# A change to a kernel

A Trainium2 kernel in raw Bass. Each change is traced through the code before it is run; then its result is given, and at the end why.

## The inputs

From the reference program:

~~~python
kernel_name = 'mk_seq_preln_d2_jaxref_r4_95ff60'
~~~

The reference program's inputs, by name, type and shape:

~~~text
L0_attn_x: float32 [4, 1024, 256]
L0_attn_Wq: float32 [512, 256]
L0_attn_Wkv_down: float32 [64, 256]
L0_attn_Wk_up: float32 [512, 64]
L0_attn_Wv_up: float32 [512, 64]
L0_attn_Wo: float32 [256, 512]
L0_ffn_w1_w: float32 [1024, 256]
L0_ffn_w1_s: float32 [1024]
L0_ffn_w2_w: float32 [1024, 256]
L0_ffn_w2_s: float32 [1024]
L0_ffn_h1_w: float32 [1024, 1024]
L0_ffn_h1_s: float32 [1024]
L0_ffn_h2_w: float32 [1024, 1024]
L0_ffn_h2_s: float32 [1024]
L0_ffn_w3_w: float32 [256, 1024]
L0_ffn_w3_s: float32 [256]
L1_attn_wq: float32 [256, 256]
L1_attn_wk: float32 [256, 256]
L1_attn_wv: float32 [256, 256]
L1_attn_wo: float32 [256, 256]
L1_ffn_w_gate: int32 [768, 256]
L1_ffn_w_up: int32 [768, 256]
L1_ffn_w_down: int32 [256, 768]
~~~

## The kernel

This version passes the check below. Parts that the changes do not touch are left out, as marked.

~~~python
from contextlib import ExitStack
import numpy as np
import concourse.bass as bass
from concourse import mybir
F32 = mybir.dt.float32
F32R = mybir.dt.float32r
I32 = mybir.dt.int32
ALU = mybir.AluOpType
ACT = mybir.ActivationFunctionType
AX = mybir.AxisListType
B, T, D = 4, 1024, 256
NT = T // 128
# ... lines 13 to 17 left out
    def sb(self, name, shape, dt=F32):
        return self.ctx.enter_context(self.nc.sbuf_tensor(f"{self.tag}_{name}", shape, dt))
    def ps(self, name, shape):
        return self.ctx.enter_context(self.nc.psum_tensor(f"{self.tag}_{name}", shape, F32))
    def sem(self, name):
        self.sems.append(self.nc.alloc_semaphore(f"s_{self.tag}_{name}"))
        return self.sems[-1]
# ... lines 25 to 30 left out
        self.eng, self.passed = eng, {}
    def wait_ge(self, sem, value):
        if self.passed.get(sem, 0) < value:
            self.passed[sem] = value
            self.eng.wait_ge(sem, value)
    def wait_free(self, ring, key):
        for sem, value in ring.freed(key):
            self.wait_ge(sem, value)
class Ring:
    def __init__(self, place, name, n, order, double=()):
        self.n, self.at, self.full_at, self.freed_by = n, {}, {}, {}
# ... lines 42 to 44 left out
        for key in order:
            first, width = place_at % n, 2 if key[0] in double else 1
# ... lines 47 to 55 left out
    def slot(self, key):
        return self.at[key]
    def full(self, key):
        return self.full_sems[self.at[key]]
    def free(self, key):
        return self.free_sems[self.at[key]]
    def filled(self, key):
        return self.full(key), self.full_at[key]
    def emptied(self, key):
        return self.free(key), self.full_at[key]
    def freed(self, key):
        return [self.emptied(k) for k in self.freed_by[key]]
def f32(ap):
    return ap.bitcast(F32)
def mm(pe, out, lhsT, rhs, start=True, stop=True):
    return pe.eng.matmul(out, lhsT, rhs, start=start, stop=stop, skip_group_check=True)
def products(pe, out, terms):
    for i, (w, x) in enumerate(terms):
        ins = mm(pe, out, w, x, i == 0, i == len(terms) - 1)
# ... lines 75 to 77 left out
class Norm:
    def __init__(self, p, n, banks, ring):
        self.n, self.banks, self.ring = n, banks, ring
        self.halves = n // 4
        self.x = p.sb("ln_x", [128, n, D])
        self.stat = p.sb("ln_stat", [128, n, 6])
# ... lines 84 to 102 stand in the diff
        dve.wait_ge(self.s_stat, self.n * i + hi)
        for t in range(lo, hi):
            dve.eng.bn_aggr(self.mv[:, t, :], self.stat[:, t, :]).then_inc(self.s_aggr)
    def eps(self, dve, i):
        dve.wait_ge(self.s_aggr, self.n * (i + 1))
        dve.wait_ge(self.s_pow, i)
# ... lines 109 to 111 left out
    def power(self, pool, i):
        pool.wait_ge(self.s_half, 1)
        pool.wait_ge(self.s_ve, i + 1)
        pool.wait_ge(self.s_scaled, self.n * i)
        pool.eng.tensor_tensor(self.rstd[:, :], self.ve[:, :], self.minus_half[:, :], ALU.pow).then_inc(self.s_pow)
    def scale(self, dve, i, lo, hi):
        dve.wait_ge(self.s_pow, i + 1)
# ... lines 119 to 124 stand in the diff
        pe.wait_free(self.ring, key)
        pe.wait_ge(self.s_scaled, self.n * i + 4 * half + 4)
        for k in range(4):
            ins = pe.eng.transpose(bank[:, 128 * k:128 * k + 128], self.x[:, 4 * half + k, 128 * f:128 * f + 128], ident)
        ins.then_inc(self.ring.full(key))
# ... lines 130 to 133 left out
        key = ("turn", i, f, half)
# ... lines 135 to 138 left out
    def turn_dve(self, dve, i, f, half):
        key = ("turn", i, f, half)
        cols = slice(512 * half, 512 * half + 512)
        dve.wait_ge(self.s_hi, self.turns(i, f, half))
        dve.eng.tensor_tensor(self.lo[:, f, cols], self.banks[self.ring.slot(key)][:, :], f32(self.hi[:, f, cols]),
                              ALU.subtract).then_inc(self.ring.free(key))
def attention_a(nc, x_in, x_out, weights, c_ident, scratch):
    NH, NG, NP, AHEAD = 2, 4, 6, 6
    SCALE = 64 ** -0.5
    UB = 2 * NG
    NU = B * UB
# ... lines 150 to 161 stand in the diff
    def latent_at(u, j):
        return u // UB + 1 if u // UB + 1 < B and (u % UB, j) == (6, 0) else None
# ... lines 164 to 183 stand in the diff
            n = 2 * (m + AHEAD)
            out += [("max", n), ("max", n + 1)] if n < STEPS else []
            out += [("out", *pending)] if pending else []
            pending = out_at(u, j)
            out += [("q", query_at(u, j))] if query_at(u, j) else []
            out += [("latent", latent_at(u, j), half) for half in range(2)] if latent_at(u, j) else []
# ... lines 190 to 197 stand in the diff
        psS = [p.ps(f"S{i}", [128, 2, 512]) for i in range(2)]
        psO = p.ps("O", [128, 512])
        psX = p.ps("X", [128, 3, 512])
        X = Ring(p, "x", 3, x_order(), double=("max",))
        norm = Norm(p, NT, [psX[:, i, :] for i in range(3)], X)
        Kh, Kl = [[p.sb(f"K{j}{i}", [128, T], F32R) for i in range(2)] for j in "hl"]
        Qh, Ql = [[p.sb(f"Q{j}{i}", [128, 512], F32R) for i in range(3)] for j in "hl"]
        M = [p.sb(f"M{i}", [128, 512], F32R) for i in range(3)]
        spread = p.sb("spread", [128, 128], F32R)
        ones = p.sb("ones", [128, 64])
        V = [p.sb(f"V{i}", [128, NT, 64]) for i in range(2)]
        P = [p.sb(f"P{i}", [128, NH, 512]) for i in range(NP)]
        wkd = [p.sb(f"wkd{i}", [128, 2, 128], F32R) for i in range(2)]
        wq = [p.sb(f"wq{i}", [128, 2, 512], F32R) for i in range(2)]
# ... lines 212 to 220 stand in the diff
        xres = [p.sb(f"xres{i}", [128, 256]) for i in range(4)]
        s_ident, s_identr, s_fill = p.sem("ident"), p.sem("identr"), p.sem("fill")
        s_raw = [p.sem(f"raw{i}") for i in range(4)]
        s_prod, s_whi, s_wlo = p.sem("prod"), p.sem("whi"), p.sem("wlo")
        s_lathi, s_qhi, s_max = p.sem("lathi"), p.sem("qhi"), p.sem("max")
# ... lines 226 to 240 stand in the diff
            b, r = divmod(u, UB)
            return b, r // 2, r % 2
# ... lines 243 to 275 stand in the diff
                sp.wait_ge(*X.emptied(("sums", u)))
                sp.wait_ge(s_rout, 16 * u)
                for h in range(NH):
                    sp.eng.dma_start(rcol[64 * h:64 * h + 64, :], total[64 * h:64 * h + 1, :]).then_inc(s_total, 16)
            def move_inverse(u):
                sp.wait_ge(s_rcol, u + 1)
                if u >= 2:
                    sp.wait_ge(s_rinv[u % 2], 32 * (u // 2))
                    sp.wait_ge(s_on, u - 1)
                sp.eng.dma_start(scratch[u % 2].rearrange("h (p c) -> (h p) c", c=8), rcol[:, :]).then_inc(s_rout, 16)
                sp.wait_ge(s_rout, 16 * (u + 1))
                for h in range(NH):
                    sp.eng.dma_start(rinv[u % 2][64 * h:64 * h + 64, :], scratch[u % 2][h].partition_broadcast(64)).then_inc(s_rinv[u % 2], 16)
# ... lines 289 to 293 left out
            def store(b, t):
                i = out_index(b, t)
                sp.wait_ge(*X.emptied(("out", b, t)))
# ... lines 297 to 304 stand in the diff
                    load_residual(*out_at(u, j))
                if rows_at(u, j):
# ... lines 307 to 319 stand in the diff
                    load_residual(b, t + 4)
            for i in range(4):
                sp.wait_ge(s_store[i], 16 * B * NT // 4)
        def scalar(eng):
            act = Engine(eng)
            def latent_high(b, half):
                key, cols = ("latent", b, half), slice(512 * half, 512 * half + 512)
# ... lines 327 to 333 stand in the diff
                key = ("q", u)
# ... lines 335 to 341 stand in the diff
                act.wait_ge(*X.filled(key))
                if b >= 2:
                    act.wait_ge(s_pv, NT * UB * (b - 1))
                act.eng.activation(V[b % 2][:, :, :], bank(key).rearrange("p (t n) -> p t n", t=NT), ACT.Copy).then_inc(X.free(key))
            def keep_rows(u):
# ... lines 347 to 350 left out
                act.eng.activation(mrow[u % 2][:, :], bank(key)[0:NH * 4, 0:128], ACT.Copy).then_inc(X.free(key))
            def exponent(n):
                act.wait_ge(s_scores, n + 1)
                if n >= NP:
# ... lines 355 to 361 stand in the diff
                b, g, half = unit(u)
                act.wait_ge(s_pv, NT * (u + 1))
                if b >= 2:
                    act.wait_ge(s_oh, out_index(b - 2, 4 * half + 3) + 1)
                    act.wait_ge(s_ol, out_index(b - 2, 4 * half + 3) + 1)
                act.eng.activation(ON[b % 2][:, g, 512 * half:512 * half + 512], psO[:, :], ACT.Copy).then_inc(s_os)
            def keep_sums(u):
                key = ("sums", u)
                act.wait_ge(*X.filled(key))
                act.wait_ge(s_total, 32 * u)
                act.eng.activation(total[:, :], bank(key), ACT.Copy).then_inc(X.free(key))
            def out_high(b, t):
                i = out_index(b, t)
                act.wait_ge(*scaled(b, t))
                if i >= 2:
                    act.wait_ge(*X.filled(("out", *divmod(i - 2, NT))))
# ... lines 378 to 390 stand in the diff
                latent_high(0, half)
# ... lines 392 to 404 stand in the diff
                    keep_out(u - 1)
# ... lines 406 to 413 left out
                    keep_rows(rows_at(u, j))
# ... lines 415 to 429 stand in the diff
            dve.eng.memset(ones[:, :], 1.0).then_inc(s_fill)
            dve.eng.memset(f32(spread[:, :]), 0.0).then_inc(s_fill)
            for i in range(3):
                dve.eng.memset(f32(M[i][:, :]), 0.0).then_inc(s_fill)
            dve.wait_ge(s_fill, 2)
# ... lines 435 to 446 stand in the diff
                dve.eng.tensor_tensor(Kl[b % 2][:, cols], bank(key), f32(Kh[b % 2][:, cols]), ALU.subtract).then_inc(X.free(key))
            def query_low(u):
                key = ("q", u)
                dve.wait_ge(s_qhi, u + 1)
                dve.eng.tensor_tensor(Ql[u % 3][:, :], bank(key), f32(Qh[u % 3][:, :]), ALU.subtract).then_inc(X.free(key))
# ... lines 452 to 484 stand in the diff
            def invert(u):
                dve.wait_ge(s_total, 32 * (u + 1))
                dve.eng.reciprocal(rcol[:, :], rcol[:, :]).then_inc(s_rcol)
            def out_low(b, t):
                cols = slice(128 * t, 128 * t + 128)
                dve.wait_ge(s_oh, out_index(b, t) + 1)
                dve.eng.tensor_tensor(osp[t % 2][1][:, :, :], ON[b % 2][:, :, cols], f32(osp[t % 2][0][:, :, :]), ALU.subtract).then_inc(s_old)
            def residual(b, t):
                key, i = ("out", b, t), out_index(b, t)
# ... lines 494 to 500 stand in the diff
            for i in range(2):
                for k in range(2):
                    dve.wait_ge(s_whi, 2 + 2 * i + k)
                    to, hi = [w[:, k, :].rearrange("p (g i n) -> p g i n", g=NG, i=2)[:, :, i, :] for w in (wq[1], f32(wq[0]))]
                    dve.eng.tensor_tensor(to, psS[i][:, k, 0:256].rearrange("p (g n) -> p g n", g=NG), hi, ALU.subtract).then_inc(s_wlo)
            for i in range(4):
                norm.turn_dve(dve, 0, i % 2, i // 2)
            for half in range(2):
# ... lines 509 to 519 stand in the diff
            for m, (u, j) in enumerate(turns()):
                for n in (2 * (m + AHEAD), 2 * (m + AHEAD) + 1):
                    if n < STEPS:
# ... lines 523 to 530 left out
                        latent_low(latent_at(u, j), half)
# ... lines 532 to 551 stand in the diff
            norm.fill(pool)
            norm.power(pool, 0)
            def scale_out(u):
                b, g, half = unit(u)
                to = ON[b % 2][:, g, 512 * half:512 * half + 512]
                pool.wait_ge(s_os, u + 1)
                pool.wait_ge(s_rinv[u % 2], 32 * (u // 2 + 1))
# ... lines 559 to 574 stand in the diff
            def out_low(b, t):
                cols = slice(128 * t, 128 * t + 128)
# ... lines 577 to 595 stand in the diff
                key, cols = ("latent", b, half), slice(512 * half, 512 * half + 512)
                pe.wait_free(X, key)
                norm.parts_ready(pe, b, half)
                terms = [x for f in range(2) for x in hilo((wkd[0][:, f, :], wkd[1][:, f, :]), (norm.hi[:, f, cols], norm.lo[:, f, cols]))]
                products(pe, bank(key), terms).then_inc(X.full(key))
            def query(u):
                b, g, half = unit(u)
                key, cols, m = ("q", u), slice(512 * half, 512 * half + 512), slice(128 * g, 128 * g + 128)
                pe.wait_free(X, key)
                norm.parts_ready(pe, b, half)
                terms = [x for f in range(2) for x in hilo((wq[0][:, f, m], wq[1][:, f, m]), (norm.hi[:, f, cols], norm.lo[:, f, cols]))]
                products(pe, bank(key), terms).then_inc(X.full(key))
            def values(b):
# ... lines 609 to 612 left out
                for t in range(NT):
                    terms = [(k[b % 2][0:64, 128 * t:128 * t + 128], identr[0:64, 0:64]) for k in (Kh, Kl)]
                    ins = products(pe, bank(key)[:, 64 * t:64 * t + 64], terms)
                ins.then_inc(X.full(key))
            def maxima(n):
                u, key = n // NT, ("max", n)
                q, kh = divmod(n % NT, 2)
                kt = Kh[u // UB % 2]
# ... lines 621 to 635 stand in the diff
                b, cols = u // UB, slice(128 * t, 128 * t + 128)
                pe.wait_ge(*X.emptied(("q", u)))
                for half in range(2):
                    pe.wait_ge(*X.emptied(("latent", b, half)))
                pe.wait_ge(s_rows[u % 3], 32 * (u // 3 + 1))
                pe.wait_ge(s_exp, n - 1)
                terms = ((Kh[b % 2], cols, Qh[u % 3]), (Kh[b % 2], cols, Ql[u % 3]), (Kl[b % 2], cols, Qh[u % 3]), (spread, slice(0, 128), M[u % 3]))
                for i, (w, c, x) in enumerate(terms):
                    for h in range(NH):
                        rows = slice(64 * h, 64 * h + 64)
                        ins = mm(pe, psS[n % 2][:, h, :], w[rows, c], x[rows, :], i == 0, i == 3)
                ins.then_inc(s_scores)
            def weigh(n):
# ... lines 649 to 652 left out
                if t == 0:
                    pe.wait_ge(s_os, u)
                for h in range(NH):
                    ins = mm(pe, psO[64 * h:64 * h + 64, :], V[b % 2][:, t, :], P[n % NP][:, h, :], t == 0, t == NT - 1)
                ins.then_inc(s_pv)
# ... lines 658 to 666 stand in the diff
                pe.wait_free(X, key)
                pe.wait_ge(s_oh, out_index(b, t) + 1)
                pe.wait_ge(*low_done(b, t))
# ... lines 670 to 681 stand in the diff
                norm.turn_pe(pe, 0, i % 2, i // 2, ident[:, :])
            pe.wait_ge(s_wlo, 1)
            for half in range(2):
                latent(0, half)
            pe.wait_ge(s_wlo, 5)
            for u in range(2):
# ... lines 688 to 705 stand in the diff
                if ahead < STEPS:
# ... lines 707 to 709 left out
                if ahead < STEPS:
# ... lines 711 to 725 left out
                        norm.turn_pe(pe, turn_at(u, j)[0], f, turn_at(u, j)[1], ident[:, :])
# ... lines 727 to 740 stand in the diff
            block.scalar(scalar)
# ... lines 742 to 754 left out
        ins = mm(pe, out, w[0][i], xs[1][i], False, i == n - 1)
    return ins
def ffn_b(nc, x_in, x_out, weights, c_ident):
# ... lines 758 to 774 left out
    with ExitStack() as ctx:
# ... lines 776 to 779 left out
        norm = Norm(p, 4, banks, R)
# ... lines 781 to 789 left out
        s_const, s_raw, s_raw3 = p.sem("const"), p.sem("raw"), p.sem("raw3")
        s_raw_h = {n: [p.sem(f"{n}{c}") for c in range(8)] for n in ("h1_w", "h2_w")}
        s_whi, s_wlo = p.sem("whi"), p.sem("wlo")
        s_hi, s_lo = p.sem("hi"), p.sem("lo")
# ... lines 794 to 834 left out
            def store(block):
                sp.wait_ge(*R.emptied(("back", block, 3)))
                sp.eng.dma_start(tokens(x_out, block), xres[:, :, :]).then_inc(s_store, 16)
# ... lines 838 to 1105 left out
        norm = Norm(p, 4, banks, R)
# ... lines 1107 to 1114 left out
        s_ident, s_raw, s_cast = p.sem("ident"), [p.sem(f"raw{i}") for i in range(3)], p.sem("cast")
        s_whi, s_wlo, s_low = p.sem("whi"), p.sem("wlo"), p.sem("low")
        s_hi, s_lo = p.sem("hi"), p.sem("lo")
# ... lines 1118 to 1124 left out
            def store(block):
                sp.wait_ge(*R.emptied(("down", block, 3)))
                sp.eng.dma_start(tokens(x_out, block), xres[block % 2][:, :, :]).then_inc(s_store[block % 2], 16)
# ... lines 1128 to 1301 left out
def attention_c(nc, x_in, x_out, weights, c_ident, c_rope, scratch):
    NH, NG, NP, LEAD = 4, 4, 2, 10
    SCALE = 16 ** -0.5
    UB = 2 * NG
    NU = B * UB
    STEPS = NU * NT
    OUT_AT = (0, 3, 5, 8, 11, 13, 16, 18)
    TAIL = [(B - 1, t) for t in range(2, NT)]
# ... lines 1310 to 1313 left out
    def norm_at(u, t):
        b, r = divmod(u, UB)
        return (b + 1, t) if b + 1 < B and r == 1 and t < 5 else None
# ... lines 1317 to 1332 left out
    def out_at(u, t):
        b, n = u // UB - 1, 8 * (u % UB) + t
        if b >= 0 and n in OUT_AT:
            return b, OUT_AT.index(n)
        return (B - 1, (t - 5) // 2) if u == NU - 1 and t in (5, 7) else None
# ... lines 1338 to 1341 left out
    EARLY = [(0, 0, what, half) for what in "kq" for half in range(2)]
# ... lines 1343 to 1373 left out
        psS = [p.ps(f"S{i}", [128, 2, 512]) for i in range(2)]
        psO = p.ps("O", [128, 512])
        psX = [p.ps(f"X{i}", [128, 512]) for i in range(3)]
        X = Ring(p, "x", 3, x_order())
        norm = Norm(p, NT, psX, X)
        KT = [p.sb(f"K{i}", [128, NH, T], F32R) for i in range(2)]
        QT = [p.sb(f"Q{i}", [128, NH, 512], F32R) for i in range(3)]
        P = [p.sb(f"P{i}", [128, NH, 512]) for i in range(NP)]
# ... lines 1382 to 1387 left out
        mraw = [p.sb(f"mraw{i}", [128, NH * 8]) for i in range(2)]
        m1 = p.sb("m1", [128, NH, 4])
# ... lines 1390 to 1392 left out
        rinv = p.sb("rinv", [128, 4, NH])
# ... lines 1394 to 1396 left out
        s_ident, s_identr, s_fill, s_ones = p.sem("ident"), p.sem("identr"), p.sem("fill"), p.sem("ones")
        s_raw, s_rope = [p.sem(f"raw{i}") for i in range(4)], p.sem("rope")
        s_whi, s_wlo = p.sem("whi"), p.sem("wlo")
# ... lines 1400 to 1402 left out
        s_max = p.sem("max")
        s_rows = [p.sem(f"rows{i}") for i in range(3)]
        s_scores, s_exp, s_pv, s_os = p.sem("scores"), p.sem("exp"), p.sem("pv"), p.sem("os")
        s_rinv, s_oh = p.sem("rinv"), p.sem("oh")
        s_xres, s_store = [p.sem(f"xres{i}") for i in range(4)], [p.sem(f"store{i}") for i in range(4)]
        names = ("q", "k", "v", "wo")
        flat = P[0][:, :, :].rearrange("p a n -> p (a n)")
# ... lines 1410 to 1423 left out
        def out_index(b, t):
            return NT * b + t
# ... lines 1426 to 1472 left out
            def store(b, t):
                i = out_index(b, t)
                sp.wait_ge(*X.emptied(("out", b, t)))
                sp.eng.dma_start(x_tiles(x_out, b)[:, t, :], xres[i % 4][:, :]).then_inc(s_store[i % 4], 16)
# ... lines 1477 to 1553 left out
            def out_high(b, t):
                key, i = ("back", b, t), out_index(b, t)
                act.wait_ge(*X.filled(key))
                if i >= 2:
                    act.wait_ge(*X.filled(("out", *divmod(i - 2, NT))))
                src = psX[X.slot(key)][:, 0:256].rearrange("p (f n) -> p f n", f=2)
                act.eng.activation(osp[t % 2][0][:, :, :], src, ACT.Copy).then_inc(s_oh)
# ... lines 1561 to 1643 left out
            def out_low(b, t):
                key = ("back", b, t)
                src = psX[X.slot(key)][:, 0:256].rearrange("p (f n) -> p f n", f=2)
                dve.wait_ge(s_oh, out_index(b, t) + 1)
                dve.eng.tensor_tensor(osp[t % 2][1][:, :, :], src, f32(osp[t % 2][0][:, :, :]), ALU.subtract).then_inc(X.free(key))
            def residual(b, t):
                key, i = ("out", b, t), out_index(b, t)
                dve.wait_ge(*X.filled(key))
                dve.wait_ge(s_xres[i % 4], 16 * (i // 4 + 1))
                dve.eng.tensor_tensor(xres[i % 4][:, :], psX[X.slot(key)][:, 0:256], xres[i % 4][:, :], ALU.add).then_inc(X.free(key))
# ... lines 1654 to 1781 left out
            def project_out(b, t):
                key, (oh, ol), wo = ("out", b, t), osp[t % 2], wr["wo"]
                pe.wait_free(X, key)
                pe.wait_ge(*X.emptied(("back", b, t)))
                terms = [x for f in range(2) for x in ((oh[:, f, :], wo[0][:, f, :]), (ol[:, f, :], wo[0][:, f, :]), (oh[:, f, :], wo[1][:, f, :]))]
                products(pe, psX[X.slot(key)][:, 0:256], terms).then_inc(X.full(key))
# ... lines 1788 to 1849 left out
    sums = [nc.dram_tensor(f"sums{i}", [2, 512], F32, kind="Internal").ap() for i in range(2)]
# ... lines 1851 to 1885 left out
    ins = {n: nc.dram_tensor(f"in_{n}", a.shape, mybir.dt.from_np(a.dtype), kind="ExternalInput").ap() for n, a in arrays.items()}
# ... lines 1887 to 1890 left out
~~~

## The check

Each version is built for the chip and then run in the instruction-level simulator with its race detector on. The run must end, and the outputs must be finite and agree with the reference within bounds. A version can fail by a data race, a semaphore race, a deadlock, NaN or inf, wrong values, a read of memory that it has not written, or a refusal by the build. The simulator fills memory that was never written with NaN and refuses most reads of bytes that still belong to an earlier tile.

## Change 1, to the kernel above

~~~diff
--- before.py
+++ after.py
@@ -84,19 +84,23 @@
         self.mv = p.sb("ln_mv", [128, n, 2])
         self.ve = p.sb("ln_ve", [128, n])
         self.rstd = p.sb("ln_rstd", [128, n])
+        self.shift = p.sb("ln_shift", [128, n])
         self.minus_half = p.sb("ln_minus_half", [128, n])
         self.hi = p.sb("ln_hi", [128, 2, n * 128], F32R)
         self.lo = p.sb("ln_lo", [128, 2, n * 128], F32R)
-        self.s_x, self.s_stat, self.s_aggr = p.sem("ln_x"), p.sem("ln_stat"), p.sem("ln_aggr")
+        self.s_x, self.s_stat, self.s_aggr = [p.sem(f"ln_x{j}") for j in range(self.halves)], p.sem("ln_stat"), p.sem("ln_aggr")
         self.s_ve, self.s_half, self.s_pow = p.sem("ln_ve"), p.sem("ln_half"), p.sem("ln_pow")
+        self.s_shift = p.sem("ln_shift")
         self.s_scaled, self.s_hi = p.sem("ln_scaled"), p.sem("ln_hi")
     def load(self, sp, i, src):
         for half in range(self.halves if i else 0):
             for f in range(2):
                 sp.wait_ge(*self.ring.filled(("turn", i - 1, f, half)))
-        sp.eng.dma_start(self.x[:, :, :], src).then_inc(self.s_x, 16)
+        for j in range(self.halves):
+            sp.eng.dma_start(self.x[:, 4 * j:4 * j + 4, :], src[:, 4 * j:4 * j + 4, :]).then_inc(self.s_x[j], 16)
     def stats(self, dve, i, lo, hi):
-        dve.wait_ge(self.s_x, 16 * (i + 1))
+        for j in range(lo // 4, (hi - 1) // 4 + 1):
+            dve.wait_ge(self.s_x[j], 16 * (i + 1))
         dve.wait_ge(self.s_scaled, self.n * i)
         for t in range(lo, hi):
             dve.eng.bn_stats(self.stat[:, t, :], self.x[:, t, :]).then_inc(self.s_stat)
@@ -119,6 +123,15 @@
         for t in range(lo, hi):
             dve.eng.tensor_scalar(self.x[:, t, :], self.x[:, t, :], self.mv[:, t, 0:1], self.rstd[:, t:t + 1],
                                   ALU.subtract, ALU.mult).then_inc(self.s_scaled)
+    def offset(self, dve, i):
+        dve.wait_ge(self.s_pow, i + 1)
+        dve.wait_ge(self.s_scaled, self.n * i)
+        dve.eng.scalar_tensor_tensor(self.shift[:, :], self.mv[:, :, 0], -1.0, self.rstd[:, :], ALU.mult, ALU.mult).then_inc(self.s_shift)
+    def scale_act(self, act, i, lo, hi):
+        act.wait_ge(self.s_shift, i + 1)
+        for t in range(lo, hi):
+            act.eng.activation(self.x[:, t, :], self.x[:, t, :], ACT.Identity, bias=self.shift[:, t:t + 1],
+                               scale=self.rstd[:, t:t + 1]).then_inc(self.s_scaled)
     def turn_pe(self, pe, i, f, half, ident):
         key = ("turn", i, f, half)
         bank = self.banks[self.ring.slot(key)]
@@ -150,12 +163,14 @@
     STEPS = NU * NT
     PAIRS = STEPS // 2
     TAIL = [(B - 1, t) for t in range(NT)]
+    EARLY = 8
     def load_at(u, j):
         b, r = divmod(u, UB)
         return b + 1 if b + 1 < B and (r, j) == (1, 0) else None
     def norm_at(u, j):
-        b, n = u // UB, 4 * (u % UB) + j - 16
-        return (b + 1, n) if b + 1 < B and 0 <= n < 5 else None
+        b, n = u // UB, 4 * (u % UB) + j
+        at = (13, 14, 17, 18, 19, 20, 21)
+        return (b + 1, at.index(n)) if b + 1 < B and n in at else None
     def turn_at(u, j):
         b, n = u // UB, 4 * (u % UB) + j - 22
         return (b + 1, n) if b + 1 < B and 0 <= n < 2 else None
@@ -164,20 +179,22 @@
     def values_at(u, j):
         return u // UB + 1 if u // UB + 1 < B and (u % UB, j) == (6, 2) else None
     def query_at(u, j):
-        return u + 2 if j == 1 and u + 2 < NU else None
+        return u + 2 if j == 0 and u + 2 < NU else None
     def rows_at(u, j):
         return u + 1 if j == 2 and u + 1 < NU else None
     def sums_at(u, j):
-        return u - 1 if j == 2 and u else None
+        return u - 1 if j == 1 and u else None
+    def way_at(u, j):
+        return u - 1 if j == 3 and 1 <= u < 5 else None
     def out_at(u, j):
-        return divmod(u - UB, NT) if j == 2 and u >= UB else None
+        return divmod(u - UB, NT) if j == 1 and u >= UB else None
     def turns():
         return [divmod(m, 4) for m in range(PAIRS)]
     def x_order():
         out = [("turn", 0, i % 2, i // 2) for i in range(4)] + [("latent", 0, half) for half in range(2)]
         out += [("q", u) for u in range(2)] + [("values", 0)]
         for n in range(2 * AHEAD):
-            out += [("max", n)]
+            out += [("max", n)] if early_banks(n) is None else []
             out += [("rows", 0)] if n == NT - 1 else []
         pending = None
         for m, (u, j) in enumerate(turns()):
@@ -190,8 +207,11 @@
             out += [("values", values_at(u, j))] if values_at(u, j) else []
             out += [("rows", rows_at(u, j))] if rows_at(u, j) else []
             out += [("turn", turn_at(u, j)[0], f, turn_at(u, j)[1]) for f in range(2)] if turn_at(u, j) else []
+            out += [("way", way_at(u, j))] if way_at(u, j) is not None else []
             out += [("sums", sums_at(u, j))] if sums_at(u, j) is not None else []
-        return out + [("out", b, t) for b, t in TAIL[:2]] + [("sums", NU - 1)] + [("out", b, t) for b, t in TAIL[2:]]
+        return out + [("sums", NU - 1)] + [("out", b, t) for b, t in TAIL]
+    def early_banks(n):
+        return n % 3 - 1 if n < 2 * AHEAD and n % 3 else None
     with ExitStack() as ctx:
         p = Place(nc, ctx, "a")
         ident, identr = p.sb("ident", [128, 128]), p.sb("identr", [128, 128], F32R)
@@ -212,9 +232,10 @@
         wo = [p.sb(f"wo{i}", [128, NG, 256], F32R) for i in range(2)]
         accd, accp = [p.sb(f"accd{i}", [128, NH, 512]) for i in range(2)], p.sb("accp", [128, NH, 512])
         mraw = [p.sb(f"mraw{i}", [128, NT, NH]) for i in range(2)]
-        m1, mneg = p.sb("m1", [128, NH, 4]), p.sb("mneg", [128, NH, 4], F32R)
+        mneg = p.sb("mneg", [128, NH, 4], F32R)
         mrow = [p.sb(f"mrow{i}", [NH * 4, 128], F32R) for i in range(2)]
         total, rcol = p.sb("total", [128, 512]), p.sb("rcol", [128, 8])
+        wraw = p.sb("wraw", [128, NG, 320])
         rinv = [p.sb(f"rinv{i}", [128, 512]) for i in range(2)]
         ON = [p.sb(f"ON{i}", [128, NG, T]) for i in range(2)]
         osp = [[p.sb(f"osp{i}{j}", [128, NG, 128], F32R) for j in "hl"] for i in range(2)]
@@ -226,15 +247,16 @@
         s_rows = [p.sem(f"rows{i}") for i in range(3)]
         s_scores, s_exp, s_pv, s_os = p.sem("scores"), p.sem("exp"), p.sem("pv"), p.sem("os")
         s_addd, s_addp = p.sem("addd"), p.sem("addp")
-        s_total, s_rcol, s_rout = p.sem("total"), p.sem("rcol"), p.sem("rout")
+        s_total, s_rcol, s_rout, s_last = p.sem("total"), p.sem("rcol"), p.sem("rout"), p.sem("last")
+        s_early, s_taken, s_way = p.sem("early"), p.sem("taken"), p.sem("way")
         s_rinv = [p.sem(f"rinv{i}") for i in range(2)]
         s_on, s_oh, s_ol, s_old = p.sem("on"), p.sem("oh"), p.sem("ol"), p.sem("old")
         s_xres, s_store = [p.sem(f"xres{i}") for i in range(4)], [p.sem(f"store{i}") for i in range(4)]
-        flat = [P[i][:, :, :].rearrange("p a n -> p (a n)") for i in range(4)]
+        flat = [P[i][:, :, :].rearrange("p a n -> p (a n)") for i in range(3)]
         raw_q = flat[0].rearrange("p (g n) -> p g n", g=NG)
-        raw_o = flat[1].rearrange("p (g n) -> p g n", g=NG)
-        raw_kv = flat[2][:, 0:512].rearrange("p (w g n) -> p w g n", w=2, g=NG)
-        raw_d = flat[3][:, 0:256].rearrange("p (k n) -> p k n", k=2)
+        raw_k = flat[1][:, 0:256].rearrange("p (g n) -> p g n", g=NG)
+        raw_d = flat[2][:, 0:256].rearrange("p (k n) -> p k n", k=2)
+        raw_v, raw_o = wraw[:, :, 0:64], wraw[:, :, 64:320]
         def x_tiles(ap, b):
             return ap[b].rearrange("(t p) d -> p t d", p=128)
         def unit(u):
@@ -243,33 +265,35 @@
         def bank(key):
             return psX[:, X.slot(key), :]
         def max_bank(n, h):
+            if early_banks(n) is not None:
+                return psS[early_banks(n)][:, h, :]
             return psX[:, (X.slot(("max", n)) + h) % 3, :]
         def p_freed_by_adds(n):
             u, t = divmod(n, NT)
-            if t in (0, 1, 4):
-                return s_addd, 2 * u + (2 if t == 4 else 1)
-            return s_addp, 5 * u + {2: 1, 3: 1, 5: 2, 6: 3, 7: 4}[t]
+            if t in (4, 5, 7):
+                return s_addd, 2 * u + (2 if t == 7 else 1)
+            return s_addp, 5 * u + {0: 1, 1: 1, 2: 2, 3: 3, 6: 4}[t]
         def out_index(b, t):
             return NT * b + t
         def scaled(b, t):
-            return s_on, UB * b + 7 + t // 4
+            return s_on, UB * b + 7 + (t - 3 if b == B - 1 and t >= 4 else t // 4)
         def low_done(b, t):
-            return (s_old, t + 1) if b == B - 1 else (s_ol, out_index(b, t) + 1)
+            return (s_old, t - 3) if b == B - 1 and t >= 4 else (s_ol, out_index(b, t) + 1)
         def sync(eng):
             sp = Engine(eng)
             norm.load(sp, 0, x_tiles(x_in, 0))
             sp.eng.dma_start(ident[:, :], c_ident).then_inc(s_ident, 16)
             sp.eng.dma_start(raw_q, weights["Wq"].rearrange("(g p) n -> p g n", p=128)).then_inc(s_raw[0], 16)
-            for i, n in enumerate(("Wk_up", "Wv_up")):
-                sp.eng.dma_start(raw_kv[:, i, :, :], weights[n].rearrange("(g p) n -> p g n", p=128)).then_inc(s_raw[2], 16)
+            sp.eng.dma_start(raw_k, weights["Wk_up"].rearrange("(g p) n -> p g n", p=128)).then_inc(s_raw[1], 16)
             for i in range(2):
-                sp.eng.dma_start(raw_d[:, :, 64 * i:64 * i + 64], weights["Wkv_down"].rearrange("(k p) n -> p k n", p=128)).then_inc(s_raw[3], 16)
-            sp.eng.dma_start(raw_o, weights["Wo"].rearrange("(g p) n -> p g n", p=128)).then_inc(s_raw[1], 16)
+                sp.eng.dma_start(raw_d[:, :, 64 * i:64 * i + 64], weights["Wkv_down"].rearrange("(k p) n -> p k n", p=128)).then_inc(s_raw[2], 16)
+            sp.eng.dma_start(raw_v, weights["Wv_up"].rearrange("(g p) n -> p g n", p=128)).then_inc(s_raw[3], 16)
+            sp.eng.dma_start(raw_o, weights["Wo"].rearrange("(g p) n -> p g n", p=128)).then_inc(s_raw[3], 16)
             def move_rows(u):
                 sp.wait_ge(*X.emptied(("rows", u)))
                 sp.wait_ge(s_scores, NT * (u - 2))
                 if u < 3:
-                    sp.wait_ge(s_fill, 5)
+                    sp.wait_ge(s_fill, 7)
                 for h in range(NH):
                     sp.eng.dma_start(f32(M[u % 3][64 * h:64 * h + 1, :]), f32(mrow[u % 2][4 * h:4 * h + 4, :])).then_inc(s_rows[u % 3], 16)
             def move_sums(u):
@@ -297,8 +321,8 @@
                 sp.eng.dma_start(x_tiles(x_out, b)[:, t, :], xres[i % 4][:, :]).then_inc(s_store[i % 4], 16)
             move_rows(0)
             for m, (u, j) in enumerate(turns()):
-                if j == 0 and u > UB:
-                    store(*divmod(u - 1 - UB, NT))
+                if j == 3 and u >= UB:
+                    store(*divmod(u - UB, NT))
                 if load_at(u, j):
                     norm.load(sp, load_at(u, j), x_tiles(x_in, load_at(u, j)))
                 if out_at(u, j):
@@ -307,13 +331,10 @@
                     move_rows(rows_at(u, j))
                 if sums_at(u, j) is not None:
                     move_sums(sums_at(u, j))
-                if j == 3 and u:
+                if j == 2 and u:
                     move_inverse(u - 1)
-            store(B - 2, NT - 1)
             for b, t in TAIL[:4]:
                 load_residual(b, t)
-            move_sums(NU - 1)
-            move_inverse(NU - 1)
             for i, (b, t) in enumerate(TAIL):
                 store(b, t)
                 if i < 4:
@@ -327,7 +348,6 @@
                 act.wait_ge(*X.filled(key))
                 if b >= 2:
                     act.wait_ge(s_scores, NT * UB * (b - 1))
-                    act.wait_ge(*X.filled(("max", NT * UB * (b - 1) - 1)))
                     act.wait_ge(*X.filled(("values", b - 2)))
                 act.eng.activation(Kh[b % 2][:, cols], bank(key), ACT.Copy).then_inc(s_lathi)
             def query_high(u):
@@ -335,7 +355,6 @@
                 act.wait_ge(*X.filled(key))
                 if u >= 3:
                     act.wait_ge(s_scores, NT * (u - 2))
-                    act.wait_ge(*X.filled(("max", NT * (u - 2) - 1)))
                 act.eng.activation(Qh[u % 3][:, :], bank(key), ACT.Copy).then_inc(s_qhi)
             def keep_values(b):
                 key = ("values", b)
@@ -355,7 +374,7 @@
                     act.wait_ge(s_pv, n - NP + 1)
                     act.wait_ge(*p_freed_by_adds(n - NP))
                 elif n == 0:
-                    act.wait_ge(s_prod, 2)
+                    act.wait_ge(s_prod, 1)
                     act.wait_ge(s_wlo, 5)
                 act.eng.activation(P[n % NP][:, :, :], psS[n % 2][:, :, :], ACT.Exp, scale=SCALE).then_inc(s_exp)
             def keep_out(u):
@@ -378,13 +397,14 @@
                 act.eng.activation(osp[t % 2][0][:, :, :], ON[b % 2][:, :, 128 * t:128 * t + 128], ACT.Copy).then_inc(s_oh)
             act.wait_ge(s_ident, 16)
             act.eng.activation(identr[:, :], ident[:, :], ACT.Copy).then_inc(s_identr)
-            act.wait_ge(s_raw[3], 32)
+            act.wait_ge(s_raw[2], 32)
             act.eng.activation(wkd[0][:, :, :], raw_d, ACT.Copy).then_inc(s_whi)
             act.wait_ge(s_prod, 1)
             for i in range(2):
                 for k in range(2):
                     to = wq[0][:, k, :].rearrange("p (g i n) -> p g i n", g=NG, i=2)[:, :, i, :]
                     act.eng.activation(to, psS[i][:, k, 0:256].rearrange("p (g n) -> p g n", g=NG), ACT.Copy).then_inc(s_whi)
+            norm.scale_act(act, 0, 0, NT)
             for i in range(4):
                 norm.turn_act(act, 0, i % 2, i // 2)
             for half in range(2):
@@ -392,13 +412,14 @@
             for u in range(2):
                 query_high(u)
             keep_values(0)
-            act.wait_ge(s_prod, 2)
-            for i in range(2):
-                rows = slice(64 * i, 64 * i + 64)
-                to = wo[0][rows, :, :].rearrange("p (k g) n -> p k (g n)", k=2)
-                act.eng.activation(to, psS[i][rows, :, :], ACT.Copy).then_inc(s_whi)
+            def way_high(i):
+                rows, g = slice(64 * (i % 2), 64 * (i % 2) + 64), slice(2 * (i // 2), 2 * (i // 2) + 2)
+                act.wait_ge(*X.filled(("way", i)))
+                act.eng.activation(wo[0][rows, g, :], bank(("way", i))[rows, :].rearrange("p (g n) -> p g n", g=2), ACT.Copy).then_inc(s_way)
             keep_rows(0)
             for m, (u, j) in enumerate(turns()):
+                if out_at(u, j):
+                    out_high(*out_at(u, j))
                 for n in (2 * m, 2 * m + 1):
                     exponent(n)
                 if j == 0 and u:
@@ -415,15 +436,15 @@
                 if turn_at(u, j):
                     for f in range(2):
                         norm.turn_act(act, turn_at(u, j)[0], f, turn_at(u, j)[1])
+                if way_at(u, j) is not None:
+                    way_high(way_at(u, j))
                 if sums_at(u, j) is not None:
                     keep_sums(sums_at(u, j))
-                if out_at(u, j):
-                    out_high(*out_at(u, j))
+                if norm_at(u, j) and norm_at(u, j)[1] >= 5:
+                    half = norm_at(u, j)[1] - 5
+                    norm.scale_act(act, norm_at(u, j)[0], 4 * half, 4 * half + 4)
             keep_out(NU - 1)
-            for b, t in TAIL[:2]:
-                out_high(b, t)
-            keep_sums(NU - 1)
-            for b, t in TAIL[2:]:
+            for b, t in TAIL:
                 out_high(b, t)
         def vector(eng):
             dve = Engine(eng)
@@ -435,12 +456,12 @@
             for h in range(NH):
                 dve.eng.memset(f32(spread[64 * h:64 * h + 1, :]), 1.0).then_inc(s_fill)
             def norm_step(b, i):
-                if i < 2:
-                    norm.stats(dve, b, 4 * i, 4 * i + 4)
-                elif i == 2:
+                if i < 4:
+                    norm.stats(dve, b, 2 * i, 2 * i + 2)
+                elif i == 4:
                     norm.eps(dve, b)
-                else:
-                    norm.scale(dve, b, 4 * (i - 3), 4 * (i - 3) + 4)
+                elif i == 5:
+                    norm.offset(dve, b)
             def latent_low(b, half):
                 key, cols = ("latent", b, half), slice(512 * half, 512 * half + 512)
                 dve.wait_ge(s_lathi, 2 * b + half + 1)
@@ -452,33 +473,37 @@
             def reduce(n):
                 u, t, key = n // NT, n % NT, ("max", n)
                 if t == 0 and u >= 2:
-                    dve.wait_ge(s_max, 2 * (u - 2) + 1)
-                dve.wait_ge(*X.filled(key))
-                first = X.slot(key)
-                if first < 2:
-                    dve.eng.tensor_reduce(mraw[u % 2][:, t, :], psX[:, first:first + 2, :], AX.X, ALU.max).then_inc(X.free(key))
+                    dve.wait_ge(s_max, u - 1)
+                if early_banks(n) is not None:
+                    dve.wait_ge(s_early, 2 * (n // 3) + n % 3)
+                    dve.eng.tensor_reduce(mraw[u % 2][:, t, :], psS[early_banks(n)][:, :, :], AX.X, ALU.max).then_inc(s_taken)
                 else:
-                    dve.eng.tensor_reduce(mraw[u % 2][:, t, 0:1], max_bank(n, 0), AX.X, ALU.max)
-                    dve.eng.tensor_reduce(mraw[u % 2][:, t, 1:2], max_bank(n, 1), AX.X, ALU.max).then_inc(X.free(key))
+                    dve.wait_ge(*X.filled(key))
+                    first = X.slot(key)
+                    if first < 2:
+                        dve.eng.tensor_reduce(mraw[u % 2][:, t, :], psX[:, first:first + 2, :], AX.X, ALU.max).then_inc(X.free(key))
+                    else:
+                        dve.eng.tensor_reduce(mraw[u % 2][:, t, 0:1], max_bank(n, 0), AX.X, ALU.max)
+                        dve.eng.tensor_reduce(mraw[u % 2][:, t, 1:2], max_bank(n, 1), AX.X, ALU.max).then_inc(X.free(key))
                 if t == NT - 1:
                     halves = mraw[u % 2][:, :, :].rearrange("p (q k) h -> p h q k", k=2)
-                    for k in range(3):
-                        dve.wait_ge(*X.emptied(("max", n - 2 + k)))
-                    dve.wait_ge(s_max, 2 * u)
-                    dve.eng.tensor_tensor(m1[:, :, :], halves[:, :, :, 0], halves[:, :, :, 1], ALU.max).then_inc(s_max)
-                    dve.wait_ge(s_max, 2 * u + 1)
+                    for k in range(n - 2, n + 1):
+                        if early_banks(k) is None:
+                            dve.wait_ge(*X.emptied(("max", k)))
+                        else:
+                            dve.wait_ge(s_taken, 2 * (k // 3) + k % 3)
                     if u:
                         dve.wait_ge(*X.filled(("rows", u - 1)))
-                    dve.eng.tensor_scalar(mneg[:, :, :], m1[:, :, :], -1.0, None, ALU.mult).then_inc(s_max)
+                    dve.eng.tensor_reduce(mneg[:, :, :], halves, AX.X, ALU.max, negate=True).then_inc(s_max)
             def add(n):
                 u, t = divmod(n, NT)
                 acc = accd[u % 2]
-                if t == 1:
+                if t == 5:
                     dve.wait_ge(s_exp, n + 1)
                     if u >= 2:
                         dve.wait_ge(*X.filled(("sums", u - 2)))
                     dve.eng.tensor_tensor(acc[:, :, :], P[(n - 1) % NP][:, :, :], P[n % NP][:, :, :], ALU.add).then_inc(s_addd)
-                elif t == 4:
+                elif t == 7:
                     dve.wait_ge(s_exp, n + 1)
                     dve.wait_ge(s_addd, 2 * u + 1)
                     dve.eng.tensor_tensor(acc[:, :, :], acc[:, :, :], P[n % NP][:, :, :], ALU.add).then_inc(s_addd)
@@ -494,7 +519,7 @@
                 dve.wait_ge(*X.filled(key))
                 dve.wait_ge(s_xres[i % 4], 16 * (i // 4 + 1))
                 dve.eng.tensor_tensor(xres[i % 4][:, :], bank(key)[:, 0:256], xres[i % 4][:, :], ALU.add).then_inc(X.free(key))
-            for i in range(5):
+            for i in range(6):
                 norm_step(0, i)
             dve.wait_ge(s_whi, 1)
             dve.eng.tensor_tensor(wkd[1][:, :, :], raw_d, f32(wkd[0][:, :, :]), ALU.subtract).then_inc(s_wlo)
@@ -509,11 +534,11 @@
                 latent_low(0, half)
             for u in range(2):
                 query_low(u)
-            for i in range(2):
-                rows = slice(64 * i, 64 * i + 64)
-                to, hi = [w.rearrange("p (k g) n -> p k (g n)", k=2) for w in (wo[1][rows, :, :], f32(wo[0][rows, :, :]))]
-                dve.wait_ge(s_whi, 6 + i)
-                dve.eng.tensor_tensor(to, psS[i][rows, :, :], hi, ALU.subtract).then_inc(s_wlo)
+            def way_low(i):
+                rows, g = slice(64 * (i % 2), 64 * (i % 2) + 64), slice(2 * (i // 2), 2 * (i // 2) + 2)
+                dve.wait_ge(s_way, i + 1)
+                dve.eng.tensor_tensor(wo[1][rows, g, :], bank(("way", i))[rows, :].rearrange("p (g n) -> p g n", g=2),
+                                      f32(wo[0][rows, g, :]), ALU.subtract).then_inc(X.free(("way", i)))
             for n in range(2 * AHEAD):
                 reduce(n)
             pending = None
@@ -532,20 +557,28 @@
                 if turn_at(u, j):
                     for f in range(2):
                         norm.turn_dve(dve, turn_at(u, j)[0], f, turn_at(u, j)[1])
+                if way_at(u, j) is not None:
+                    way_low(way_at(u, j))
                 if m:
                     for n in (2 * m - 2, 2 * m - 1):
                         add(n)
-                if j == 3 and u:
+                if j == 2 and u:
                     invert(u - 1)
                 if norm_at(u, j):
                     norm_step(*norm_at(u, j))
-            for b, t in TAIL:
+            add(STEPS - 1)
+            key = ("sums", NU - 1)
+            dve.wait_ge(*X.filled(key))
+            for t in range(4):
+                cols = slice(128 * t, 128 * t + 128)
+                ins = dve.eng.reciprocal(rinv[1][:, cols], bank(key)[:, cols])
+                ins.then_inc(X.free(key) if t == 3 else s_last)
+            for b, t in TAIL[:4]:
+                residual(b, t)
+            for b, t in TAIL[4:]:
                 out_low(b, t)
-                if t not in (0, 4):
+                if t > 4:
                     residual(b, t - 1)
-                if t == 3:
-                    residual(b, t)
-                    invert(NU - 1)
             residual(*TAIL[-1])
         def gpsimd(eng):
             pool = Engine(eng)
@@ -559,16 +592,16 @@
                 pool.eng.tensor_tensor(to, to, rinv[u % 2][:, :], ALU.mult).then_inc(s_on)
             def add(n):
                 u, t = divmod(n, NT)
-                if t in (0, 1, 2, 4):
+                if t not in (1, 2, 3, 6):
                     return
                 pool.wait_ge(s_exp, n + 1)
-                if t == 3:
+                if t == 1:
                     pool.wait_ge(s_addp, 5 * u)
                     pool.eng.tensor_tensor(accp[:, :, :], P[(n - 1) % NP][:, :, :], P[n % NP][:, :, :], ALU.add).then_inc(s_addp)
                 else:
-                    pool.wait_ge(s_addp, 5 * u + t - 4)
+                    pool.wait_ge(s_addp, 5 * u + min(t, 4) - 1)
                     pool.eng.tensor_tensor(accp[:, :, :], accp[:, :, :], P[n % NP][:, :, :], ALU.add).then_inc(s_addp)
-                if t == NT - 1:
+                if t == 6 and u < NU - 1:
                     pool.wait_ge(s_addp, 5 * u + 4)
                     pool.wait_ge(s_addd, 2 * u + 2)
                     pool.eng.tensor_tensor(accd[u % 2][:, :, :], accd[u % 2][:, :, :], accp[:, :, :], ALU.add).then_inc(s_addp)
@@ -577,19 +610,24 @@
                 pool.wait_ge(s_oh, out_index(b, t) + 1)
                 pool.eng.tensor_tensor(osp[t % 2][1][:, :, :], ON[b % 2][:, :, cols], f32(osp[t % 2][0][:, :, :]), ALU.subtract).then_inc(s_ol)
             for m, (u, j) in enumerate(turns()):
+                if out_at(u, j):
+                    out_low(*out_at(u, j))
                 if m:
                     for n in (2 * m - 2, 2 * m - 1):
                         add(n)
-                if j == 1 and u >= 2:
+                if j == 0 and u >= 2:
                     scale_out(u - 2)
-                if norm_at(u, j) and norm_at(u, j)[1] == 2:
+                if norm_at(u, j) and norm_at(u, j)[1] == 4:
                     norm.power(pool, norm_at(u, j)[0])
-                if out_at(u, j):
-                    out_low(*out_at(u, j))
-            for n in (STEPS - 2, STEPS - 1):
-                add(n)
-            for u in (NU - 2, NU - 1):
-                scale_out(u)
+            scale_out(NU - 2)
+            add(STEPS - 2)
+            for b, t in TAIL[:4]:
+                out_low(b, t)
+            pool.wait_ge(s_os, NU)
+            for t in range(4):
+                to, cols = ON[1][:, NG - 1, 512 + 128 * t:640 + 128 * t], slice(128 * t, 128 * t + 128)
+                pool.wait_ge(*((s_last, t + 1) if t < 3 else X.emptied(("sums", NU - 1))))
+                pool.eng.tensor_tensor(to, to, rinv[1][:, cols], ALU.mult).then_inc(s_on)
         def tensor(eng):
             pe = Engine(eng)
             def latent(b, half):
@@ -621,15 +659,20 @@
                 pe.wait_ge(s_qhi, u + 1)
                 for half in range(2):
                     pe.wait_ge(s_lathi, 2 * (u // UB) + half + 1)
-                pe.wait_free(X, key)
+                if early_banks(n) is None:
+                    pe.wait_free(X, key)
+                elif n >= 3:
+                    pe.wait_ge(s_taken, 2 * (n // 3 - 1) + n % 3)
+                else:
+                    pe.wait_ge(s_wlo, 5)
                 for h in range(NH):
                     rows = slice(64 * h, 64 * h + 64)
                     ins = mm(pe, max_bank(n, h), Qh[u % 3][rows, 128 * q:128 * q + 128], kt[rows, 512 * kh:512 * kh + 512])
-                ins.then_inc(X.full(key))
+                ins.then_inc(X.full(key) if early_banks(n) is None else s_early)
             def max_rows(u):
                 key = ("rows", u)
                 pe.wait_free(X, key)
-                pe.wait_ge(s_max, 2 * u + 2)
+                pe.wait_ge(s_max, u + 1)
                 mm(pe, bank(key)[0:NH * 4, 0:128], mneg[:, :, :].rearrange("p h q -> p (h q)"), identr[:, :]).then_inc(X.full(key))
             def scores(n):
                 u, t = divmod(n, NT)
@@ -658,9 +701,20 @@
             def sums(u):
                 key = ("sums", u)
                 pe.wait_free(X, key)
-                pe.wait_ge(s_addp, 5 * u + 5)
-                for h in range(NH):
-                    ins = mm(pe, bank(key)[64 * h:64 * h + 64, :], ones[:, :], accd[u % 2][:, h, :])
+                pe.wait_ge(s_addp, 5 * u + (5 if u < NU - 1 else 4))
+                pe.wait_ge(s_addd, 2 * u + 2)
+                terms = (accd[u % 2],) if u < NU - 1 else (accd[u % 2], accp)
+                for i, acc in enumerate(terms):
+                    for h in range(NH):
+                        ins = mm(pe, bank(key)[64 * h:64 * h + 64, :], ones[:, :], acc[:, h, :], i == 0, i == len(terms) - 1)
+                ins.then_inc(X.full(key))
+            def way(i):
+                key, rows = ("way", i), slice(64 * (i % 2), 64 * (i % 2) + 64)
+                pe.wait_free(X, key)
+                pe.wait_ge(s_raw[3], 32)
+                for k in range(2):
+                    g = 2 * (i // 2) + k
+                    ins = mm(pe, bank(key)[rows, 256 * k:256 * k + 256], raw_v[rows, g, :], raw_o[rows, g, :])
                 ins.then_inc(X.full(key))
             def project_out(b, t):
                 key, (oh, ol) = ("out", b, t), osp[t % 2]
@@ -670,12 +724,12 @@
                 terms = [x for g in range(NG) for x in ((oh[:, g, :], wo[0][:, g, :]), (ol[:, g, :], wo[0][:, g, :]), (oh[:, g, :], wo[1][:, g, :]))]
                 products(pe, bank(key)[:, 0:256], terms).then_inc(X.full(key))
             pe.wait_ge(s_raw[0], 16)
-            pe.wait_ge(s_raw[2], 32)
+            pe.wait_ge(s_raw[1], 16)
             for k in range(2):
                 for g in range(NG):
                     for i in range(2):
                         rows = slice(64 * i, 64 * i + 64)
-                        ins = mm(pe, psS[i][:, k, 64 * g:64 * g + 64], raw_q[rows, g, 128 * k:128 * k + 128], raw_kv[rows, 0, g, :])
+                        ins = mm(pe, psS[i][:, k, 64 * g:64 * g + 64], raw_q[rows, g, 128 * k:128 * k + 128], raw_k[rows, g, :])
             ins.then_inc(s_prod)
             pe.wait_ge(s_ident, 16)
             for i in range(4):
@@ -688,18 +742,12 @@
                 query(u)
             pe.wait_ge(s_identr, 1)
             values(0)
-            pe.wait_ge(s_raw[1], 16)
-            for g in range(NG):
-                for i in range(2):
-                    rows, cols = slice(64 * i, 64 * i + 64), slice(256 * (g % 2), 256 * (g % 2) + 256)
-                    ins = mm(pe, psS[i][rows, g // 2, cols], raw_kv[rows, 1, g, :], raw_o[rows, g, :])
-            ins.then_inc(s_prod)
             for n in range(2 * AHEAD):
                 maxima(n)
                 if n == NT - 1:
                     max_rows(0)
             pe.wait_ge(s_fill, 7)
-            pe.wait_ge(s_wlo, 7)
+            pe.wait_ge(s_taken, EARLY)
             pending = None
             for m, (u, j) in enumerate(turns()):
                 ahead = 2 * (m + AHEAD)
@@ -727,14 +775,14 @@
                 if m:
                     for n in (2 * m - 2, 2 * m - 1):
                         weigh(n)
+                if way_at(u, j) is not None:
+                    way(way_at(u, j))
                 if sums_at(u, j) is not None:
                     sums(sums_at(u, j))
             for n in (STEPS - 2, STEPS - 1):
                 weigh(n)
-            for b, t in TAIL[:2]:
-                project_out(b, t)
             sums(NU - 1)
-            for b, t in TAIL[2:]:
+            for b, t in TAIL:
                 project_out(b, t)
         with nc.Block() as block:
             block.sync(sync)
~~~

### Trace

1. The hunks in order.
- Norm: new `shift` [128,n]; `s_x` becomes a list, one per 4 tiles; `load` splits; `stats` waits per half; new `offset` (DVE) and `scale_act` (ACT).
- Schedule: `norm_at` list of 7, `query_at` j==0, `sums_at` j==1, new `way_at`, `out_at` j==1, TAIL order, `early_banks`.
- Buffers: `m1` dropped, `wraw` [128,4,320] added, raw views moved to P[0..2], semaphores `s_last`, `s_early`, `s_taken`, `s_way`.
- sync: raw loads renumbered, `s_fill` 7, stores and inverse moved, last `move_sums`/`move_inverse` removed.
- ACT: Kh/Qh waits lose one line each; `scale_act`, `way_high`, `out_high` moved.
- DVE: `norm_step`, `reduce`, `mneg` with negate, `add` at t 5 and 7, `way_low`, tail with reciprocal into `rinv[1]`.
- Pool: adds at t 1,2,3,6; scale_out at j==0; tail multiplies.
- PE: early maxima into psS, `sums` with two terms at the end, `way`, removed `wo` products.

2. Load and statistics. `s_x[j]` gets one DMA of 16 per load, so `16 * (i + 1)` is exact, and load i+1 waits on all turns of i. `norm_step` i=0 covers tiles 0-1, and `range(lo // 4, (hi - 1) // 4 + 1)` gives half 0; i=2 covers 4-5, half 1. The reload waits only on "turn" filled, while `self.x` was last read by those transposes, and ACT's writes precede them through `s_scaled`. ffn_b and ffn_d use `Norm(p, 4, ...)` with halves=1, so `s_x[0]` counts as before.

3. Does `norm.load` ordering against other readers of `s_x` break? Unprinted lines could name `norm.s_x`, but none shown does.

4. `offset` waits `s_pow` i+1; `mv` was aggregated before `eps`, which waits `s_aggr`. `self.shift` is rewritten in round i after `s_scaled >= n*i`, by which time ACT has read it. Inputs `mv[:, :, 0]` and `rstd` are [128,8], SBUF. ACT reads `rstd` written by Pool: `s_shift >= i+1` is set by DVE after its wait on `s_pow`, so the order is transitive. x loaded by DMA reaches ACT through stats, aggr, ve, pow, shift. x read by bn_stats likewise finishes before aggr. Pool's power waits `s_scaled n*i`, covering ACT reads of old rstd. mv rewritten by bn_aggr next round: stats waits `s_scaled >= n*i`, after ACT, and offset precedes. Closed. `s_scaled` in ffn is still incremented by DVE `scale`; in a only by ACT. With one incrementer, ordered.

5. Norm schedule: indices 13,14,17..21 in b. Load at (u%UB=1,j=0), n=4. Steps 0..3 are stats, 4 eps plus power on Pool, 5 offset, 6 nothing on DVE; ACT does halves at 5 and 6. Turns at n=22,23. ACT at n=20 waits for s_shift; DVE offset at n=20 waits on Pool power at n=19. Pool at n=19 waits `s_ve`. No cycle by that route.

6. Weights. `raw_k` is flat[1][:,0:256] in P[1], `raw_d` P[2], `raw_q` P[0]. exponent(0) overwrites P[0] after `s_prod>=1`, `s_wlo>=5`; P[1] raw_k is read by the same prod; P[2] raw_d is read by ACT itself (whi, same engine) and DVE's wkd[1], wlo 1. exponent(1), (2) follow on the same queue. Does s_wlo 5 mean all? DVE order: wkd[1], then four wq low, so 5 is all. `raw_v`, `raw_o` live in `wraw`, both on `s_raw[3]`, 2x16=32, waited at 32. Good. `raw_v[rows,g,:]` as lhsT is K=64, M=64; output rows 0-63 or 64-127 in the bank: matmul on row group rows and column group rows, as before.

7. PSUM early banks. `early_banks(n)`: n%3=1 gives 0, 2 gives 1, for n<12: n=1,2,4,5,7,8,10,11, eight uses, EARLY=8. `s_early` value for n: 2*(n//3)+n%3: 1→1, 2→2, 4→3, 11→8. `s_taken` likewise. PE before n=1,2 waits `s_wlo>=5`, so psS is drained of wq; ACT reads of psS precede wlo through s_whi. n=4 waits s_taken 2*0+1=1, covering bank 0. scores(0) starts after `s_taken>=8`. Good. The bank spans [128,2,512]: h selects, each one bank.

The ring: x_order skips early n but `reduce` n=7 waits: k=5,6,7 → 5 early: s_taken 4; 6 emptied; 7: s_taken 5. Are earlier reduces k<5 complete? DVE in-order engine and s_taken>=5 is counted. max 0 and 3 through in-order writes; the same engine's earlier instructions complete in order, and the two-slot reduce's first half without increment precedes the second. Those are older by several instructions. Fine.
Does the PE order match the ring at start? rows 0 after n=7. In x_order `n == NT - 1` appends rows outside the condition. matches.

8. mraw reuse: `s_max >= u-1` for u>=2: reduce u-2 done, incremented to u-1. PE `max_rows(u)` waits u+1. mneg rewrite waits rows u-1 filled. `mneg` F32R written by tensor_reduce with `negate=True`: shape [128,NH,4] from `p h q k`, X reduces k; negated max. Output -max as before; operand 4D input [128,2,4,2]. Legal if the builder's negate exists; it is a plain reduction option.

9. Kh overwrite. Removed wait: `X.filled(("max", NT*UB*(b-1)-1))`. Kept: `s_scores >= NT*UB*(b-1)`. maxima of step n are issued on PE before scores of n, since ahead = 2(m+6), and the TensorE page says MATMULs complete in program order. For Qh: `s_scores >= NT*(u-2)` means unit u-3's scores done; its maxima earlier. Closed.

10. query_at moves to j==0. In turn (u,0), query u+2 writes Qh[(u+2)%3], last used by u-1, whose scores must reach NT*u. ACT query_high(u+2) waits `s_scores >= 8u`; at turn (u,0) m=4u, scores 2m = 8u..; ACT's exponent(2m) before it waits 8u+1. Query's need: maxima for u+2 begin at n=8(u+2)=16+8u, ahead=8u+12 at that turn; fine. M rows as before; `s_fill` totals: ones 1, spread memset, 3 M, 2 spread rows =7. Fine, and all seven need counts without circularity.

11. Pool and DVE adds. DVE t=5: P[4]+P[5] → count 2u+1; t=7 → 2u+2. Pool t=1: P[0]+P[1] (5u+1); t=2 waits `5u+min(2,4)-1`=5u+1; t=3 waits 5u+2; t=6 waits 5u+3; final 5u+5. `p_freed_by_adds`: 0,1→1; 2→2; 3→3; 6→4; 4,5→2u+1; 7→2u+2. Right. NP=6: exponent(n) for slot n-6. exponent(6) waits add 0:1. Deadlock: add(n) at turn m covers 2m-2, 2m-1; exponent(2m) needs P of 2m-6; available. accp at u+1 t=1 waits 5(u+1): final add done. accd at t=5 waits sums u-2 filled. For the final unit, accp is read by sums(63... NU-1) after addp 5u+4, then nobody overwrites. NU=32.
add(STEPS-2) on Pool: t=6, u=31; loop last m adds 8*31+4,5 → return for 4,5. At the end add(STEPS-2) is t=6. DVE add(STEPS-1) t=7; STEPS-2 t=6 is not DVE's. Good. `s_addd` for the loop includes t=5 (m=127 adds 252,253: t=4,5). Good.

12. Sums, inverse. sums(u-1) at j==1 of turn u on PE needs addp 5(u-1)+5, final add of Pool, which happens at j==0 of turn u (n = 2m-2, 2m-1 = t 6,7). It waits s_addd 2(u-1)+2 by DVE t=7, also in j==0. Good. ACT keep_sums(u-1) at j==1; SP move_sums j==1; DVE invert at j==2 waits s_total 32(u); SP move_inverse at j==2. ACT's `total` waits s_total 32u. Pool scale_out(u-2) at j==0 of u. rinv[(u-1)%2] overwritten by move_inverse(u-1) waiting `s_on >= u-1-1`: for v=u-1, s_on v-1 means scale_out(v-2) done. Good. s_on increments by scale_out order. out_at(u,j): b=(u-8)//8 with u-8 divided by NT=8: u=8 gives (0,0) at j==1, needing s_on 7+0 =7: units 0..6, (half 0 of all g; unit index r//2 g, r%2 half; unit 6 is g3 half0). scale_out(6) at u=8 j=0 on Pool: good, Pool issues it before out_low at u=8,j=1. t=4: u=12, s_on 8. scaled uses UB*b+8. Good.

13. ACT at u=8,j=1: out_high(0,0) comes before exponents of that turn and waits scale_out(6) of Pool j==0, which waits rinv[0] 32*4, requiring move_inverse(6) at u=7,j=2. Earlier turns. No cycle. out_high's osp wait on filled("out", i-2): project_out printed pending style; PE out i-2 issued a turn after its unit; ACT at (10,1) waits out(0,0), issued near (8,2). Fine. Pool out_low at start of (u,1) waits s_oh from ACT, then adds; exponents depend on adds of older steps; ACT out_high precedes exponents. Pool out_low waits only ACT's first item. Fine. Does Pool's osp low overwrite need the previous product? It follows s_oh, itself after filled.

14. SP: at j==3, u>=8 store(0,0..) of the same unit: residual pending at (u,2) on DVE. load_residual at j==1 of out i, its lines partly omitted; uses xres[i%4], store i-4 earlier. For the last u=31, store(2,7) is at (31,3). x_out index fine. TAIL load_residual 24..27 after stores. Store b=2,t=7 inside loop, so `store(B - 2, NT - 1)` removal loses nothing.

15. Ring order for sums against way and turn. In the loop x_order: values, rows, turn, way, sums; PE: unseen rows/turn then way, then sums. way at j==3, u 1..4, sums at j==1, so the two never share a turn. Turn at b n=22,23: u%8=5, j=2,3; way u<5: n≤19. No sharing. rows at j==2. latents at (6,0) now with query at j==0: x_order places q before latent; PE's lines for these are partly omitted (711 to 725). "out" pending at j==2 only, vs q at j==0, formerly j==1 and pending at j==3. DVE's order in turn (m): reduce, out pending, query_low, latent_low. q at (6,0) and latents of b+1 both in ring before; ring waits are per key and the engines' loop order appears q then latent in x_order. Values at (6,2).

ACT order in a turn: exponents, keep_out, omitted lines, keep_rows, values, turns, way, sums. ACT at (u,0): keep_out(u-1) waits s_pv 8u, weigh(2m-1) in PE's turn m; before that PE does query in the turn (needs ring free), scores. Query key freed by DVE. PE `query(u+2)` waits ring slots freed by preceding maxes; then latent after query needs slot of keys three back: e.g. latent half 1 needs slot used three keys earlier: max n+1's (double), q... ring of 3: order max n (2), max n+1 (2), q, latent0, latent1. latent1's slot was max n+1's second or q? max n at 0,1; n+1 at 2,0; q 1; l0 2; l1 0. All predecessors are maxes, freed by DVE. Then next turn's max takes 1,2, needing q freed by query_low: ACT query_high at (6,0). ACT at (6,0) does exponents then keep_out (waits weigh at PE end of the same turn), PE does not wait on q there. Fine.

16. `way` low/high: bank(("way",i))[rows,:] 512 columns; way writes 256*k columns for g=2*(i//2)+k. wo[0][rows,g,:], rows parity i%2: i=0..3 cover rows halves × g pairs. Completed by u=4; first project_out at u=8 reads wo on PE. Order: PE project_out waits s_oh, s_ol. s_oh's ACT instruction follows way_high on ACT, so completion in order, covering wo[0]. wo[1] by DVE way_low: PE's wait on X ring reuse of way slots after `X.free(("way",3))` gives order, since later keys reuse that slot. Is way's waiting `s_way` i+1 fine? One ACT incrementer. Previously `s_wlo` 7 was waited; now ring covers. Matmuls with start in one bank, two groups: first (k=0) start, complete; second start clears bits only. Rows 64-127 at column tile 64. Good.

17. Tail. PE: sums(31) after weigh; key sums placed in x_order before all TAIL outs. DVE `residual` pending: out for (31,1) is pending, handled at (31,2) so empty by the end. ACT keep_out(31), then out_high(3,0..): scaled(3,0) = 24+7=31: scale_out(30) on Pool. That waits rinv[0] 32*16=move_inverse(30) at (31,2). Pool: scale_out(30), then add(254), out_low t=0..3. out_high(3,2) waits filled out(3,0), PE project after sums(31), which needs addp 5*31+4 from add(254) ahead of out_low. Good. The DVE: add(255), then waits sums filled, reciprocals. rinv[1] last read by scale_out(29) and its DMA write for u=29. Does DVE wait on scale_out(29) (Pool reads rinv[1])? sums(31) filled came after addp 159, Pool add(254), issued after scale_out(30). Pool cores complete in program order per core, and the semaphore of the later instruction covers all cores; DVE is ordered through PE. And u=30's own DMA goes to rinv[0]. DMA write u=29 before scale_out(29). Good.

18. Pool's multiplies wait s_last 1,2,3 then emptied sums; `to` ON[1], g=3, cols 512+; unit 31 = b3,g3,half1. s_os NU=32. s_on goes 31+1..4: scaled(3,4) = 24+7+1=32, t=7: 35. Good. osp low for TAIL 4..7 by DVE s_old t-3: 1..4. DVE order: residual 0..3, out_low(4), out_low 5, residual 4... residual(3) is given; t=5 does residual 4, finally 7. out_high(4) on ACT waits filled out(3,2). out_low(3,4) writes osp[0][1] after s_oh. project_out(3,4) ring slot: freed by out(3,1) residual. No cycle. ON read: DVE out_low reads Pool's write through s_oh from ACT's wait. Good. SP: stores of 28.. after load_residual t+4 following store.

19. ACT's initial order: norm.scale_act(0) after waiting s_prod and wq copies; DVE's offset is step 5 before wkd low. power(0) on Pool at start. DVE offset waits s_pow, Pool waits s_ve. No cycle. `norm_step` on DVE waits nothing from ACT. Space: m1 and P unchanged, wraw 5 KiB adds, no printable total.

20. Weighing: every traced wait closes. The riskiest new access is DVE's direct reciprocal into `rinv[1]`, closed by PE's `pe.wait_ge(s_addp, ...)` following Pool's `scale_out(NU - 2)`; next is wo[1] with no own wait, closed by ring reuse. Remaining doubt is SBUF space and the omitted lines. Forecast: it passes.

Verdict before the run: it passes the check (chance of passing: 77 in 100).

### Result

The version passed the check. It also gave the right result on a Trainium2 chip.

## Why change 1 passed

A near version deadlocked:

~~~text
DeadlockException: Deadlock detected!
simulate(): machine quiescent with 7 timeline(s) still parked — deadlock:
  Core 0: DVE waits for PE, PE waits for DVE.
  The program has branches, so an instruction said to be still to come may never run.
  Core 0: DVE is stuck at I-3255 (EventSemaphore, just before kernel.py:521): s_a_xfull2 (Sem102) is 132 and must be >= 133. PE I-8749 (Matmult, kernel.py:71) would add 1, but comes 12 instructions after I-8737, where PE is stuck; 1 more instruction would add to it.
[cut]
~~~

From that version to this one:

~~~diff
--- before.py
+++ after.py
@@ -574,5 +574,6 @@
                 ins = dve.eng.reciprocal(rinv[1][:, cols], bank(key)[:, cols])
                 ins.then_inc(X.free(key) if t == 3 else s_last)
-                residual(B - 1, t)
+            for b, t in TAIL[:4]:
+                residual(b, t)
             for b, t in TAIL[4:]:
                 out_low(b, t)
~~~

The tail's order on DVE is where it could most easily have broken. X has three slots, and the sums bank is freed only by the last reciprocal: `ins.then_inc(X.free(key) if t == 3 else s_last)`. The order ends `[("sums", NU - 1)] + [("out", b, t) for b, t in TAIL]`. With single-width keys after sums, out(3,0) and out(3,1) take the other two slots and out(3,2) takes the slot of sums. PE's `pe.wait_free(X, key)` for out(3,2) therefore needs all four reciprocals.

The passing version issues all four before `for b, t in TAIL[:4]:` reaches a residual, so DVE frees the slot before it waits for out(3,2).

The near version called `residual(B - 1, t)` inside the reciprocal loop. At t=2 DVE waits for out(3,2) to fill, PE waits for the sums slot, and reciprocal t=3 stands behind DVE's wait.

The message fits: DVE parked just before the residual add on `s_a_xfull2`, PE parked 12 instructions before the incrementing Matmult, and `project_out` issues 4 × 3 = 12 matmuls, which fits if its later waits are not instructions of their own. Of its waits for out(3,2), only `pe.wait_free(X, key)` is met by DVE; `s_oh` comes from ACT and `s_ol` from Pool. One later adder matches out(3,5) in the same slot. That the key is out(3,2) is likely, since the message names no key. The rule, a slot's freer must not be queued behind a wait for that slot's next filler, comes from the code.

The trace in hindsight. The forecast was right, but the trace did not test the place that matters. Steps 17 and 18 decided the tail. They listed the reciprocals and then the residuals, and step 18 tested "project_out(3,4) ring slot", then closed with "No cycle", without asking which slot out(3,2) needs: that of sums, freed at reciprocal t=3.

Step 11, "read by sums(63... NU-1)": NU-1 is 31. Step 19, "m1 and P unchanged": the diff drops m1, 32 bytes per partition; wraw adds 5120 and ln_shift 32. Its "`norm_step` on DVE waits nothing from ACT" holds for round 0 only: later `stats` and `offset` wait on `s_scaled`, which ACT now increments in attention_a.

Step 15 rested on left-out lines of PE and Ring. Its ACT order "keep_rows, values, turns" is wrong: `if turn_at(u, j):` is the line right after `keep_rows(rows_at(u, j))`, so the values copy does not stand between them. That order also leaves out `out_high`, which now heads the turn, and `scale_act`, which ends it. Step 8 guessed at `negate=True`. The pass settles that the build accepts negate and the space. Step 20 ranked the `rinv[1]` write as riskiest; its ordering argument holds.

To carry over. When a change has one engine free a ring slot in several steps and interleaves other waits, work out the slot of each key waited for, and check that no wait needs the slot whose release is queued behind it.
